# A change to a kernel

A Trainium2 kernel in raw Bass. Each change is traced through the code before it is run; then its result is given, and at the end why.

## The inputs

From the reference program:

~~~python
kernel_name = 'mk_vit_tower_d1_tok_img1024_r4_b50127'
~~~

The reference program's inputs, by name, type and shape:

~~~text
x: float32 [64, 3, 96, 96]
L0_tok_W: float32 [256, 768]
L0_tok_b: float32 [256]
L0_tok_class_token: float32 [1, 1, 256]
L0_tok_pos_embedding: float32 [1, 37, 256]
L0_attn_Wq: float32 [256, 256]
L0_attn_bq: float32 [256]
L0_attn_Wk: float32 [256, 256]
L0_attn_bk: float32 [256]
L0_attn_Wv: float32 [256, 256]
L0_attn_bv: float32 [256]
L0_attn_Wo: float32 [256, 256]
L0_attn_bo: float32 [256]
L0_attn_R: float32 [16, 16]
L0_ffn_rms_w: float32 [256]
L0_ffn_gate_w: float32 [8, 256]
L0_ffn_W1: float32 [8, 256, 1024]
L0_ffn_b1: float32 [8, 1024]
L0_ffn_W2: float32 [8, 1024, 256]
L0_ffn_b2: float32 [8, 256]
~~~

## The kernel

This version passes the check below. Parts that the changes do not touch are left out, as marked.

~~~python
from contextlib import ExitStack
import concourse.bass as bass
from concourse import mybir
F32 = mybir.dt.float32
F32R = mybir.dt.float32r
I32 = mybir.dt.int32
ALU = mybir.AluOpType
ACT = mybir.ActivationFunctionType
AX = mybir.AxisListType
P = 128
IMGS, N = 64, 37
T = IMGS * N
NT = -(-T // P)
D = 256
KD = D // P
PIX = 768
KP = PIX // P
HD = 16
GI = 8
NG = IMGS // GI
GC = GI * N
SL = 64
NE, FF = 8, 1024
KF = FF // P
NS = (T + NE * (P - 1)) // P
LN_EPS, RMS_EPS, Z_EPS = 1e-5, 1e-6, 1e-8
KB = 1024
def pipeline(eng, n, skew, body, first=None, by=2, start=0):
    lo = first or (skew + 1 + by) // by * by
    hi = n // by * by
    for i in range(start, lo):
        body(i, i % by)
    with eng.Fori(lo // by, hi // by) as j:
        for u in range(by):
            body(by * j + u, u)
    for i in range(hi, n + skew):
        body(i, i % by)
def inside(i, n):
    return not isinstance(i, int) or 0 <= i < n
def after(eng, sem, count):
    if not isinstance(count, int) or count > 0:
        eng.wait_ge(sem, count)
def settle(eng, sem, count, settled, value):
    if not isinstance(count, int):
        eng.wait_ge(settled, value)
    eng.wait_ge(sem, count)
def vit_kernel(nc, xin, w_all, Rm, tok_b, cls_tok, pos, small_d, bo, W1, b1, W2, b2, consts, ids, out):
    with ExitStack() as ctx:
        def at(name, shape, dt, offset):
            return nc.alloc_sbuf_tensor_at(name, shape, dt, offset=offset)
        def sem(name):
            return ctx.enter_context(nc.semaphore(name))
        arena_bytes = 212832
        base = -(-nc.sbuf_base // 32) * 32
        ctx.enter_context(nc.sbuf_tensor("arena", [P, arena_bytes // 4], F32))
        class Region:
            def __init__(self, start, end):
                self.at, self.end = start, end
            def put(self, name, shape, dt):
                size = 4
                for s in shape[1:]:
                    size *= s
                size = -(-size // 32) * 32
                t = at(name, shape, dt, base + self.at)
                self.at += size
                assert self.at <= self.end, (name, self.at, self.end)
                return t
        EB = 4 * (KD * FF + KF * D)
        wff = at("wff", [P, NE, KD * FF + KF * D], F32, base)
        WEMB = KP * D
        WQKV = 3 * KD * D
# ... lines 72 to 82 left out
        s_sb = mid.put("s_sb", [P, KD, GC], F32)
# ... lines 84 to 95 left out
        top = Region(top0, arena_bytes)
        cst = top.put("cst", [P, 5 * P + 2], F32)
        ident, mask = cst[:, 0:P], cst[:, P:2 * P]
        upper, ones = cst[:, 2 * P:3 * P], cst[:, 3 * P:4 * P]
        iota = cst[:, 4 * P:5 * P]
        valid = cst[:, 5 * P:5 * P + 1]
# ... lines 102 to 104 left out
        rms_c = small[:, 3 * KD:4 * KD]
        gate_sb = small[:, 4 * KD:].rearrange("p (k e) -> p k e", k=KD)
        eps_ln = top.put("eps_ln", [P, 1], F32)
        eps_n = top.put("eps_n", [P, 1], F32)
        eps_z = top.put("eps_z", [P, 1], F32)
        gate_rms = top.put("gate_rms", [P, KD, NE], F32)
        unit = top.put("unit", [P, NE * NT], F32)
        mr = top.put("mr", [P, NT, 2], F32)
        std = top.put("std", [P, 2], F32)
        rstd = top.put("rstd", [P, 2], F32)
        mvt = [top.put(f"mvt{p}", [P, 2], F32) for p in range(2)]
        bn = [top.put(f"bn{p}", [P, 6], F32) for p in range(2)]
        gidx = top.put("gidx", [P, NS], I32)
# ... lines 118 to 135 left out
        blk = ph2.put("blk", [P, P], F32)
        r_hi = ph2.put("r_hi", [P, P], F32R)
        r_lo = ph2.put("r_lo", [P, P], F32R)
        q_hi = ph2.put("q_hi", [P, KD, GC], F32R)
# ... lines 140 to 143 left out
        s_q = ph2.put("s_q", [P, KD, GC], F32)
# ... lines 145 to 148 left out
        ones_r = work.put("ones_r", [P, P], F32R)
# ... lines 150 to 160 left out
        g_tok = [late3.put(f"g_tok{p}", [P, D], F32) for p in range(2)]
        gT = [late3.put(f"gT{p}", [P, KD, P], F32) for p in range(2)]
        R = NE * NT
        rw = Region(work_start, arena_bytes)
        sp_hot = rw.put("sp_hot", [P, NT, P], F32R)
        rr = Region(h_start, bias_start)
        onehot = rw.put("onehot", [P, NE, NT], F32)
        rt1 = rw.put("rt1", [P, NE, NT], F32)
        rt2 = rw.put("rt2", [P, NE, NT], F32)
        tot = rw.put("tot", [P, NE, NT], F32)
        mx = rw.put("mx", [P, NT], F32)
        t19 = [t19_0, t19_1, t19_2] + [rw.put(f"t19_{i}", [P, NT], F32) for i in range(3, 6)]
        slot_i = rw.put("slot_i", [P, NT], I32)
# ... lines 174 to 191 left out
        bank = [ctx.enter_context(nc.psum_tensor(f"bank{i}", [P, 2, 512], F32)) for i in range(4)]
        def bk(i):
            return bank[i // 2][:, i % 2, :]
        rows_d = nc.dram_tensor("rows_scratch", [NT * P, D + 2], F32).ap()
# ... lines 196 to 208 left out
        ).split():
            s[name] = sem(name)
        S = type("S", (), s)
        x_in = [S.x_in0, S.x_in1, S.x_in2, S.x_in3]
        row_in, o_saved = [S.row_in0, S.row_in1], [S.o_saved0, S.o_saved1]
        block = ctx.enter_context(nc.Block())
        PIECES = [1, 2, NT - 3, NT - 2]
        def piece(wq, wo, c):
            return wq[:, c, :, :].rearrange("p k d -> p (k d)") if c < 3 else wo[:].rearrange("p k d -> p (k d)")
        CST = 16 * 5
        WO_BANK = (0, 1, 5, 6)
        HB = KP // 2
        @block.sync
        def _(sp):
            def load_x(i, p):
                after(sp, S.x_lo_ready, 2 * (i - 3))
                sp.dma_start(x_raw[p][:], xin[bass.ds(i, 1)].rearrange("a p k t -> (a p) k t")
                             if not isinstance(i, int) else xin[i]).then_inc(x_in[p], 16)
            wh = HB * D
            sp.dma_start(w_raw[:, 0:wh], w_all[:, 0:wh]).then_inc(S.w_in0, 16)
            load_x(0, 0)
            sp.dma_start(w_raw[:, wh:WEMB], w_all[:, wh:WEMB]).then_inc(S.w_in1, 16)
            for o in (0, 64):
                sp.dma_start(tab_raw[o:o + N, :], pos[0]).then_inc(S.tab_in, 16)
                sp.dma_start(tab_add[o:o + 1, :], cls_tok[0]).then_inc(S.tab_in, 16)
                sp.dma_start(tab_add[o + 1:o + N, :], tok_b[None, :].broadcast_to([N - 1, D])).then_inc(S.tab_in, 16)
            load_x(1, 1)
            load_x(2, 2)
            sp.dma_start(cst[:], consts).then_inc(S.cst_in, 16)
            load_x(3, 3)
            sp.dma_start(small[:], small_d).then_inc(S.cst_in, 16)
            sp.dma_start(id1[:], ids).then_inc(S.cst_in, 16)
            for o in (0, 64):
                sp.dma_start(bo_raw[o:o + 1, :], bo[None, :]).then_inc(S.cst_in, 16)
            sp.dma_start(w_raw[:, WEMB:], w_all[:, WEMB:]).then_inc(S.w_rest_in, 16)
            sp.wait_ge(S.rbd_zero, 1)
            for h in range(P // HD):
                sp.dma_start(rbd_raw[h * HD:(h + 1) * HD, h * HD:(h + 1) * HD], Rm).then_inc(S.r_in, 16)
            with sp.Fori(1, NT // 4) as j:
                for p in range(4):
# ... lines 249 to 251 left out
            def load_expert(e, done):
                sp.dma_start(wff[:, e, 0:KD * FF].rearrange("p (k f) -> p k f", k=KD),
                             W1[e].rearrange("(k p) f -> p k f", p=P)).then_inc(done, 16)
                sp.dma_start(wff[:, e, KD * FF:].rearrange("p (k d) -> p k d", k=KF),
                             W2[e].rearrange("(k p) d -> p k d", p=P)).then_inc(done, 16)
# ... lines 257 to 259 left out
            load_expert(5, S.wff_in)
            sp.wait_ge(S.out_ready, NG)
            for e in range(2, 5):
                load_expert(e, S.wff_in)
            pair = NE // 4
            for c in range(5):
# ... lines 266 to 269 left out
                if c < 4:
                    sp.dma_start(b1_bc[:, c * pair:(c + 1) * pair, :],
                                 b1[None, c * pair:(c + 1) * pair].broadcast_to([P, pair, FF])).then_inc(S.bias_in, 16)
            sp.wait_ge(S.g_ready, NT)
            sp.dma_start(rows_d[:, D:].rearrange("(i p) d -> p i d", p=P), mr[:]).then_inc(S.mr_saved, 16)
            sp.dma_start(b2_bc[:], b2[None].broadcast_to([P, NE, D])).then_inc(S.bias_in, 16)
            sp.wait_ge(S.logits_mm, NT)
            for e in range(6, NE):
# ... lines 278 to 289 left out
            def body(i, p):
                for h in range(2):
                    settle(pool, S.x_hi_ready, 2 * i + h + 1, S.cst_in, CST)
                    after(pool, S.emb_mm if h else S.emb_half, i - 1)
                    ks = slice(h * HB, h * HB + HB)
                    nc.gpsimd.tensor_tensor(x_lo[p % 2][:, ks, :], x_raw[p][:, ks, :], x_hi[p % 2][:, ks, :].bitcast(F32),
                                            ALU.subtract).then_inc(S.x_lo_ready, 1)
# ... lines 297 to 300 left out
            def low_out(i, p):
                settle(pool, S.oh_ready, i + 1, S.cst_in, CST)
                after(pool, S.wo_mm, i - 3)
                nc.gpsimd.tensor_tensor(ol[p][:], outT[:, :, bass.ds(i * P, P)], oh[p][:].bitcast(F32),
                                        ALU.subtract).then_inc(S.ol_ready, 1)
# ... lines 306 to 312 left out
            def gather(t, p):
                pool.wait_ge(S.gather_table, 1)
                after(pool, S.x_ready, t - 1)
                after(pool, S.row_copied, t - 1)
                after(pool, row_in[p], 16 * (t // 2))
                nc.gpsimd.tensor_copy(gi[p][:], gidx[:, bass.ds(t, 1)]).then_inc(S.gi_ready, 1)
                pool.wait_ge(S.gi_ready, t + 1)
                nc.gpsimd.tensor_tensor(spare[:], spare[:], spare[:], ALU.add)
                nc.gpsimd.indirect_dma_start(
                    row[p][:], None, rows_d, bass.IndirectOffsetOnAxis(ap=gi[p][:, 0:1], axis=0)
                ).then_inc(row_in[p], 16)
            def scatter(t, p):
                if isinstance(t, int):
                    pool.wait_ge(S.tables, 1)
                settle(pool, S.o_ready, t + 1, S.tables, 1)
                after(pool, o_saved[p], 16 * (t // 2))
                nc.gpsimd.tensor_copy(si[p][:], sidx[:, bass.ds(t, 1)]).then_inc(S.si_ready, 1)
                pool.wait_ge(S.si_ready, t + 1)
                nc.gpsimd.tensor_tensor(spare[:], spare[:], spare[:], ALU.add)
                nc.gpsimd.indirect_dma_start(
                    out_rows, bass.IndirectOffsetOnAxis(ap=si[p][:, 0:1], axis=0), o_sb[p][:], None,
                    bounds_check=T - 1, oob_is_err=False).then_inc(o_saved[p], 16)
            def body4(t, p):
                if inside(t, NS):
                    gather(t, p)
                if inside(t - 3, NS):
                    scatter(t - 3, 1 - p)
# ... lines 340 to 343 left out
        def _(act):
            def w_half(h):
                act.wait_ge(S.w_in1 if h else S.w_in0, 16)
                nc.scalar.copy(wemb_hi[:, h * HB:(h + 1) * HB, :].rearrange("p k d -> p (k d)"),
                               w_raw[:, h * HB * D:(h + 1) * HB * D]).then_inc(S.w_emb_hi, 1)
            w_half(0)
            def body(i, p):
                if inside(i, NT):
                    act.wait_ge(x_in[p], 16 * (i // 4 + 1))
                    for h in range(2):
                        after(act, S.emb_mm if h else S.emb_half, i - 1)
                        ks = slice(HB, KP + 1) if h else slice(0, HB)
                        nc.scalar.copy(x_hi[p % 2][:, ks, :], x_raw[p][:, ks, :]).then_inc(S.x_hi_ready, 1)
                    if isinstance(i, int) and i == 0:
                        w_half(1)
                    if isinstance(i, int) and i == 1:
                        act.wait_ge(S.zeroed, 5)
                j = i - 2
                if inside(j, NT):
                    act.wait_ge(S.var_ready, j + 1)
                    nc.scalar.activation(std[:, p % 2:p % 2 + 1], mvt[p % 2][:, 1:2], ACT.Sqrt,
                                         bias=eps_ln[:, 0:1]).then_inc(S.std_ready, 1)
                j = i - 3
                if inside(j, NT):
                    act.wait_ge(S.xhat_T, j + 1)
                    nc.scalar.copy(xn_hi[:, :, bass.ds(j * P, P)],
                                   bk(3 - p % 2)[:, 0:D].rearrange("p (k t) -> p k t", k=KD)).then_inc(S.xn_hi_ready, 1)
                if isinstance(i, int) and i in PIECES:
                    act.wait_ge(S.w_rest_in, 16)
                    c = PIECES.index(i)
                    nc.scalar.copy(piece(wq_hi, wo_hi, c), w_raw[:, WEMB + c * KD * D:WEMB + (c + 1) * KD * D]).then_inc(S.w_hi, 1)
                    if c == 3:
                        act.wait_ge(S.r_in, 16 * (P // HD))
                        nc.scalar.mul(r_hi[:], rbd_raw[:], 0.25).then_inc(S.w_hi, 1)
            pipeline(act, NT, 3, body, 4, 4)
            def proj(g, mm, pair, hi, hi_ready, sq, sq_ready, bias_row, free):
                act.wait_ge(mm, g + 1)
                after(act, free, g)
                for m in range(KD):
                    ins = nc.scalar.activation(hi[:, m, :], bank[pair][:, m, 0:GC], ACT.Identity,
                                               bias=b_c[:, bias_row, m:m + 1])
                ins.then_inc(hi_ready, 1)
                for m in range(KD):
                    ins = nc.scalar.activation(sq[:, m, :], bank[pair][:, m, 0:GC], ACT.Square,
                                               bias=b_c[:, bias_row, m:m + 1])
                ins.then_inc(sq_ready, 1)
            def pairs(g, js):
                for j in js:
                    act.wait_ge(S.pair_T, 4 * g + j + 1)
                    after(act, S.kv_mm, 4 * g + j - 1)
                    nc.scalar.copy(kv_t[j % 2][:], bk(6 + j % 2)).then_inc(S.pair_ready, 1)
            def residual(i, p):
                q = p % 2
                if inside(i, NT):
                    after(act, S.wo_mm, i - 3)
                    nc.scalar.copy(oh[p][:], outT[:, :, bass.ds(i * P, P)]).then_inc(S.oh_ready, 1)
                j = i - 2
                if inside(j, NT):
                    act.wait_ge(S.h2_bn, j + 1)
                    nc.scalar.copy(h_tok[:, bass.ds(j, 1), :].rearrange("p a d -> p (a d)"),
                                   bk(WO_BANK[(p + 2) % 4])[:, 0:D]).then_inc(S.h2_kept, 1)
                    act.wait_ge(S.h2_mv, j + 1)
                    nc.scalar.activation(std[:, q:q + 1], mvt[q][:, 1:2], ACT.Sqrt, bias=eps_n[:, 0:1],
                                         scale=1.0 + RMS_EPS).then_inc(S.h2_std, 1)
                j = i - 3
                if inside(j, NT):
                    act.wait_ge(S.gT_mm, j + 1)
                    nc.scalar.copy(gT[1 - q][:].rearrange("p k t -> p (k t)"), bk(3 - q)[:, 0:D]).then_inc(S.gT_ready, 1)
            def attend(i, p):
# ... lines 413 to 416 left out
                    residual(1, 1)
                if inside(h, NG):
                    act.wait_ge(S.s_mm, h + 1)
                    after(act, S.out_ready, h)
                    nc.scalar.activation(s_sb[:], bank[3][:, :, 0:GC], ACT.Identity, bias=eps_z[:, 0:1],
                                         scale=-2.0 * HD).then_inc(S.s_copied, 1)
                    pairs(h, (0, 1))
                if inside(g, NG):
                    proj(g, S.q_mm, 0, q_hi, S.q_hi_ready, s_q, S.sq_ready, 0, S.fq_mm)
                    proj(g, S.k_mm, 1, k_hi, S.k_hi_ready, s_k, S.sk_ready, 1, S.fk_mm)
                if inside(h, NG):
                    pairs(h, (2, 3))
                if inside(g, NG):
                    act.wait_ge(S.fq_mm, g + 1)
                    after(act, S.o_mm, g - 1)
                    nc.scalar.activation(qp[p][:], bank[0][:, :, 0:GC], ACT.Exp).then_inc(S.qp_ready, 1)
                    act.wait_ge(S.fk_mm, g + 1)
                    after(act, S.kv_mm, 4 * (g - 1))
                    nc.scalar.activation(kp[p][:, :, :, 0:N], bank[1][:, :, 0:GC].rearrange("p m (b t) -> p m b t", b=GI),
                                         ACT.Exp).then_inc(S.kp_ready, 1)
            pipeline(act, NG, 1, attend, 2)
            act.wait_ge(S.kv_mm, 4 * NG)
            act.wait_ge(S.tail_zero, 2)
            residual(2, 2)
            act.wait_ge(S.out_ready, NG)
            pipeline(act, NT, 3, residual, 4, 4, start=3)
            act.wait_ge(S.rt, 3)
            nc.scalar.activation(rt2[:], rt1[:], ACT.Exp).then_inc(S.rt_act, 1)
            def body4(i, p):
                q = 1 - p
# ... lines 447 to 451 left out
                def silu(t):
                    if inside(t, NS):
                        act.wait_ge(S.pre_act, t + 1)
                        nc.scalar.activation(act_f[p][:], act_f[p][:], ACT.Silu).then_inc(S.act_ready, 1)
                def rows(t):
                    if inside(t, NS):
                        act.wait_ge(S.x_T, t + 1)
                        after(act, S.s1_mm, t - 1)
                        for k in range(KD):
                            ins = nc.scalar.mul(xT[q][:, k, :], bk(6)[:, k * P:(k + 1) * P], rms_c[:, k:k + 1])
                        ins.then_inc(S.xT_ready, 1)
# ... lines 463 to 471 left out
        def _(dve):
            V = nc.vector
# ... lines 474 to 485 left out
            dve.wait_ge(S.tab_done, 1)
            V.tensor_copy(tab[0:N, :], tab_raw[0:N, :])
            V.tensor_copy(tab_tmp[64:64 + N, :], tab_raw[64:64 + N, :]).then_inc(S.tab_hi, 1)
            dve.wait_ge(S.tab_hi, 1)
            V.tensor_tensor(tab[64:64 + N, :], tab_raw[64:64 + N, :], tab_tmp[64:64 + N, :].bitcast(F32),
                            ALU.subtract).then_inc(S.tab_done, 1)
            dve.wait_ge(S.cst_in, CST)
            V.tensor_scalar(blk[:], mask, -0.5 / HD, None, ALU.mult).then_inc(S.blk_done, 1)
            V.tensor_tensor(gate_rms[:], gate_sb, rms_c[:, :, None].broadcast_to([P, KD, NE]), ALU.mult).then_inc(S.gate_done, 1)
            def body(i, p):
                j = i - 1
                if inside(j, NT):
                    dve.wait_ge(S.emb_mm, j + 1)
                    V.tensor_copy(h_tok[:, bass.ds(j, 1), :].rearrange("p a d -> p (a d)"),
                                  bk(1 - p)[:, 0:D]).then_inc(S.h_ready, 1)
                    V.bn_stats(bn[1 - p][:], bk(1 - p)[:, 0:D]).then_inc(S.bn_done, 1)
                    settle(dve, S.bn_done, j + 1, S.cst_in, CST)
                    V.bn_aggr(mvt[1 - p][:], bn[1 - p][:]).then_inc(S.var_ready, 1)
                j = i - 2
                if inside(j, NT):
                    dve.wait_ge(S.std_ready, j + 1)
                    V.reciprocal(rstd[:, p:p + 1], std[:, p:p + 1]).then_inc(S.rstd_ready, 1)
                    dve.wait_ge(S.rstd_ready, j + 1)
                    dve.wait_ge(S.h_ready, j + 1)
                    after(dve, S.xhat_T, j - 1)
                    V.tensor_scalar(xhat[p][:], h_tok[:, bass.ds(j, 1), :].rearrange("p a d -> p (a d)"),
                                    mvt[p][:, 0:1], rstd[:, p:p + 1],
                                    ALU.subtract, ALU.mult).then_inc(S.xhat_ready, 1)
                j = i - 3
                if inside(j, NT):
                    dve.wait_ge(S.xn_hi_ready, j + 1)
                    V.tensor_tensor(xn_lo[:, :, bass.ds(j * P, P)],
                                    bk(3 - p)[:, 0:D].rearrange("p (k t) -> p k t", k=KD),
                                    xn_hi[:, :, bass.ds(j * P, P)].bitcast(F32), ALU.subtract).then_inc(S.xn_lo_ready, 1)
                if isinstance(i, int) and i - 1 in PIECES:
                    c = PIECES.index(i - 1)
                    dve.wait_ge(S.w_hi, c + 1)
                    V.tensor_tensor(piece(wq_lo, wo_lo, c), w_raw[:, WEMB + c * KD * D:WEMB + (c + 1) * KD * D],
                                    piece(wq_hi, wo_hi, c).bitcast(F32), ALU.subtract).then_inc(S.w_split, 1)
                    if c == 3:
                        dve.wait_ge(S.w_hi, 5)
                        V.scalar_tensor_tensor(r_lo[:], rbd_raw[:], 0.25, r_hi[:].bitcast(F32), ALU.mult,
                                               ALU.subtract).then_inc(S.w_split, 1)
            pipeline(dve, NT, 3, lambda i, p: body(i, p % 2), 4, 4)
            V.tensor_copy(ones_r[:], ones)
            V.memset(bo_split[:].bitcast(F32), 0.0).then_inc(S.bo_hi, 1)
            dve.wait_ge(S.bo_hi, 1)
            V.tensor_copy(bo_split[0:1, :], bo_raw[0:1, :])
            V.tensor_copy(bo_tmp[64:65, :], bo_raw[64:65, :]).then_inc(S.bo_hi, 1)
            dve.wait_ge(S.bo_hi, 2)
            V.tensor_tensor(bo_split[64:65, :], bo_raw[64:65, :], bo_tmp[64:65, :].bitcast(F32),
                            ALU.subtract).then_inc(S.bo_ready, 1)
            def low_part(g, pair, bias_row, hi, hi_ready, other, lo, lo_ready, free):
                dve.wait_ge(hi_ready, g + 1)
                dve.wait_ge(other, g + 1)
                after(dve, free, g)
                for m in range(KD):
                    ins = V.scalar_tensor_tensor(lo[:, m, :], bank[pair][:, m, 0:GC], b_c[:, bias_row, m:m + 1],
                                                 hi[:, m, :].bitcast(F32), ALU.add, ALU.subtract)
                ins.then_inc(lo_ready, 1)
            def mask_kv(g, p, half_i):
                dve.wait_ge(S.kv_mm, 4 * g + 2 * half_i + 2)
                after(dve, S.o_mm, g)
                for u in range(2):
                    ins = V.tensor_tensor(kv_sb[:, half_i, u, :].rearrange("p (a c) -> p a c", a=4),
                                          bk(4 + u).rearrange("p (a c) -> p a c", a=4),
                                          mask[:, None, :].broadcast_to([P, 4, P]), ALU.mult)
                ins.then_inc(S.kv_ready, 1)
            def attend(i, p):
                g, h = i, i - 1
                if inside(h, NG):
                    dve.wait_ge(S.s_copied, h + 1)
                    V.reciprocal(s_sb[:], s_sb[:]).then_inc(S.z_ready, 1)
                if inside(g, NG):
                    dve.wait_ge(S.v_mm, g + 1)
                    after(dve, S.pair_T, 4 * (g - 1))
                    for m in range(KD):
                        ins = V.tensor_scalar(vt[p][:, m, :, 0:N], bank[2][:, m, 0:GC].rearrange("p (b t) -> p b t", b=GI), b_c[:, 2, m:m + 1], None, ALU.add)
                    ins.then_inc(S.v_ready, 1)
                    low_part(g, 0, 0, q_hi, S.q_hi_ready, S.sq_ready, q_lo, S.q_lo_ready, S.fq_mm)
                if inside(h, NG):
                    mask_kv(h, 1 - p, 0)
                if inside(g, NG):
                    low_part(g, 1, 1, k_hi, S.k_hi_ready, S.sk_ready, k_lo, S.k_lo_ready, S.fk_mm)
                if inside(h, NG):
                    mask_kv(h, 1 - p, 1)
                    dve.wait_ge(S.z_ready, h + 1)
                    dve.wait_ge(S.o_mm, h + 1)
                    V.tensor_tensor(outT[:, :, bass.ds(h * GC, GC)], bank[2][:, :, 0:GC], s_sb[:],
                                    ALU.mult).then_inc(S.out_ready, 1)
            dve.wait_ge(S.tail_zero, 2)
            pipeline(dve, NG, 1, attend, 2)
            def stats(i, p):
# ... lines 579 to 586 left out
                if inside(j, NT):
                    dve.wait_ge(S.h2_std, j + 1)
                    V.reciprocal(mvt[q][:, 1:2], std[:, q:q + 1]).then_inc(S.h2_rstd, 1)
                    dve.wait_ge(S.h2_kept, j + 1)
                    dve.wait_ge(S.h2_rstd, j + 1)
                    V.tensor_copy(mr[:, bass.ds(j, 1), :].rearrange("p a s -> p (a s)"), mvt[q][:])
                    after(dve, S.gT_mm, j - 1)
                    V.tensor_scalar(g_tok[q][:], h_tok[:, bass.ds(j, 1), :].rearrange("p a d -> p (a d)"),
                                    mvt[q][:, 0:1], mvt[q][:, 1:2],
                                    ALU.subtract, ALU.mult).then_inc(S.g_ready, 1)
            pipeline(dve, NT, 2, stats, 4, 4)
            def it(x):
                return x[:, None, :].broadcast_to([P, NE, NT])
            def ex(x):
                return x[:, :, None].broadcast_to([P, NE, NT])
            tiles_last = "p e i -> p i e"
            flat = "p e i -> p (e i)"
            done = {}
            def r(name, ins):
                done[name] = len(done) + 1
                ins.then_inc(S.rt, 1)
            def need(name):
                dve.wait_ge(S.rt, done[name])
            dve.wait_ge(S.logits_mm, NT)
            logit = bk(4)[:, 0:R]
            logit_ei = logit.rearrange("p (i e) -> p e i", e=NE)
            r("max", V.tensor_reduce(mx[:], logit.rearrange("p (i e) -> p i e", e=NE), AX.X, ALU.max))
            need("max")
            r("is_max", V.tensor_tensor(onehot[:], logit_ei, it(mx), ALU.is_equal))
            r("below", V.tensor_tensor(rt1[:], logit_ei, it(mx), ALU.subtract))
            prio = iota[:, NE:0:-1]
            need("is_max")
            r("prio", V.tensor_tensor(onehot[:], onehot[:], ex(prio), ALU.mult))
            need("prio")
            r("first", V.tensor_reduce(t19[0][:], onehot[:].rearrange(tiles_last), AX.X, ALU.max))
            need("first")
            r("onehot", V.tensor_tensor(onehot[:], it(t19[0]), ex(prio), ALU.is_equal))
            need("onehot")
            r("valid", V.tensor_scalar(onehot[:, :, NT - 1], onehot[:, :, NT - 1], valid, None, ALU.mult))
            dve.wait_ge(S.rt_act, 1)
            r("sum", V.tensor_reduce(t19[1][:], rt2[:].rearrange(tiles_last), AX.X, ALU.add))
            dve.wait_ge(S.rt_pe, 1)
            r("tot", V.tensor_copy(tot[:].rearrange("p e i -> p (e i)"), bk(6)[:, 0:R]))
            need("sum")
            r("score", V.reciprocal(t19[1][:], t19[1][:]))
# ... lines 632 to 637 left out
            r("before", V.tensor_tensor(tot[:], rt1[:], tot[:], ALU.subtract))
# ... lines 639 to 653 left out
            r("starts", V.tensor_tensor(t8[3][:], t8[2][:], t8[1][:], ALU.subtract))
            need("starts")
            r("offset", V.scalar_tensor_tensor(t8[4][:], t8[3][:], float(P), tot[:, :, 0], ALU.mult, ALU.subtract))
            need("offset")
            r("slots", V.tensor_tensor(rt1[:], rt1[:], ex(t8[4]), ALU.add))
            need("slots")
            r("own", V.tensor_tensor(rt1[:], rt1[:], onehot[:], ALU.mult))
            need("own")
            r("slot", V.tensor_reduce(t19[3][:], rt1[:].rearrange(tiles_last), AX.X, ALU.add))
            need("slot")
            r("slot_i", V.tensor_copy(slot_i[:], t19[3][:]))
            need("slot_i")
            r("st_i", V.tensor_scalar(st_i[:], slot_i[:], 7, None, ALU.arith_shift_right))
# ... lines 667 to 673 left out
            V.tensor_tensor(st_hot[:], iota[:, None, 0:NS].broadcast_to([P, NT, NS]),
                            t19[4][:, :, None].broadcast_to([P, NT, NS]), ALU.is_equal).then_inc(S.st_hot_ready, 1)
            need("sp")
            for a, b in ((0, NT // 2), (NT // 2, NT)):
                V.tensor_tensor(sp_hot[:, a:b, :], iota[:, None, :].broadcast_to([P, b - a, P]),
                                t19[5][:, a:b, None].broadcast_to([P, b - a, P]), ALU.is_equal).then_inc(S.hot_ready, 1)
                if a == 0:
                    dve.wait_ge(S.st_hot_ready, 1)
                    V.tensor_tensor(payload[:, :, 1, :], st_hot[:], sc_hi[:].bitcast(F32)[:, :, None].broadcast_to([P, NT, NS]),
                                    ALU.mult).then_inc(S.payload_ready, 1)
            r("passed", V.tensor_tensor(cmp26[:], iota[:, 0:NS, None].broadcast_to([P, NS, NE]),
                                        t8[2][:, None, :].broadcast_to([P, NS, NE]), ALU.is_ge))
# ... lines 686 to 689 left out
            dve.wait_ge(S.hot_mm, NT)
            V.tensor_scalar(gidx[:], bk(7)[:, 0:NS], -1.0, 0.0, ALU.add, ALU.max).then_inc(S.gather_table, 1)
            r("empty", V.tensor_scalar(t26[1][:], bk(7)[:, 0:NS], 0.0, 4096.0, ALU.is_equal, ALU.mult))
            r("score_part", V.tensor_copy(t26[2][:], bk(7)[:, NS:2 * NS]))
# ... lines 694 to 697 left out
            def body4(i, p):
# ... lines 699 to 715 left out
                if inside(t, NS):
# ... lines 717 to 722 left out
                    V.scalar_tensor_tensor(o_sb[q][:], y_sb[:], slot_score[:, bass.ds(t, 1)], h2c[q][:],
                                           ALU.mult, ALU.add).then_inc(S.o_ready, 1)
                t = i - 1
                if inside(t, NS):
# ... lines 727 to 729 left out
                if inside(i, NS):
                    dve.wait_ge(row_in[p], 16 * (i // 2 + 1))
                    after(dve, S.x_T, i - 1)
                    V.tensor_scalar(x_sb[p][:], row[p][:, 0:D], row[p][:, D:D + 1], row[p][:, D + 1:D + 2],
                                    ALU.subtract, ALU.mult).then_inc(S.x_ready, 1)
            dve.wait_ge(S.tables, 1)
            pipeline(dve, NS, 3, body4)
        @block.tensor
        def _(pe):
            def mm(o, lhsT, rhs, first, last):
                return nc.tensor.matmul(o, lhsT, rhs, start=first, stop=last, skip_group_check=True)
            def mm3(o, w, x, first, last):
                mm(o, w[1], x[0], first, False)
                mm(o, w[0], x[1], False, False)
                return mm(o, w[0], x[0], False, last)
            def project(g, which, pair):
                for m in range(KD):
                    for k in range(KD):
                        ins = mm3(bank[pair][:, m, 0:GC],
                                  (wq_hi[:, which, k, m * P:(m + 1) * P], wq_lo[:, which, k, m * P:(m + 1) * P]),
                                  (xn_hi[:, k, bass.ds(g * GC, GC)], xn_lo[:, k, bass.ds(g * GC, GC)]),
                                  k == 0, k == KD - 1)
                return ins
            def stage1(i, p):
                if inside(i, NT):
# ... lines 755 to 763 left out
                        if k == HB - 1:
                            ins.then_inc(S.emb_half, 1)
                    if isinstance(i, int) and i == 0:
                        pe.wait_ge(S.tab_done, 2)
                    mm(bk(p)[:, 0:D], x_hi[p][:, KP, :], tab[:], False, True).then_inc(S.emb_mm, 1)
                if isinstance(i, int) and i == NT:
                    pe.wait_ge(S.w_split, 5)
                    pe.wait_ge(S.xn_lo_ready, -(-GC // P))
                    project(0, 2, 2).then_inc(S.v_mm, 1)
                j = i - 2
                if inside(j, NT):
                    pe.wait_ge(S.xhat_ready, j + 1)
                    after(pe, S.xn_lo_ready, j - 1)
                    for k in range(KD):
                        ins = nc.tensor.transpose(bk(2 + p)[:, k * P:(k + 1) * P], xhat[p][:, k * P:(k + 1) * P], ident)
                    ins.then_inc(S.xhat_T, 1)
            pipeline(pe, NT, 2, stage1)
            def feature(g, pair, hi, lo, sq):
                for m in range(KD):
                    mm3(bank[pair][:, m, 0:GC], (r_hi[:], r_lo[:]), (hi[:, m, :], lo[:, m, :]), True, False)
                    ins = mm(bank[pair][:, m, 0:GC], blk[:], sq[:, m, :], False, True)
                return ins
            def pair_T(g, p, j):
                pe.wait_ge(S.kp_ready, g + 1)
                pe.wait_ge(S.v_ready, g + 1)
                after(pe, S.pair_ready, 4 * g + j - 1)
                if j < 2:
                    pe.wait_ge(S.s_copied, g + 1)
                o = bk(6 + j % 2)
                for c, buf in enumerate((vt[p], kp[p])):
                    for m in range(KD):
                        ins = nc.tensor.transpose(o[:, (2 * c + m) * P:(2 * c + m + 1) * P], buf[:, m, 2 * j:2 * j + 2, :].rearrange("p b t -> p (b t)"),
                                                  ident)
                ins.then_inc(S.pair_T, 1)
            def pair_kv(g, j):
                pe.wait_ge(S.pair_ready, 4 * g + j + 1)
                if j == 2:
                    pe.wait_ge(S.kv_ready, 2 * g + 1)
                for u in range(2):
                    for m in range(KD):
                        ins = mm(bk(4 + u)[:, ((j % 2) * 2 + m) * P:((j % 2) * 2 + m + 1) * P],
                                 kv_t[j % 2][64 * u:64 * u + N, (2 + m) * P:(3 + m) * P],
                                 kv_t[j % 2][64 * u:64 * u + N, m * P:(m + 1) * P], True, True)
                ins.then_inc(S.kv_mm, 1)
            def residual(i, p):
                q = p % 2
                if inside(i, NT):
                    after(pe, S.h2_kept, i - 3)
                    o = bk(WO_BANK[p])[:, 0:D]
                    mm(o, ident, h_tok[:, bass.ds(i, 1), :].rearrange("p a d -> p (a d)"), True, False)
                    mm(o, ones_r[:], bo_split[:], False, False)
                    pe.wait_ge(S.ol_ready, i + 1)
                    for m in range(KD):
                        ins = mm3(o, (oh[p][:, m, :], ol[p][:, m, :]), (wo_hi[:, m, :], wo_lo[:, m, :]),
                                  False, m == KD - 1)
                    ins.then_inc(S.wo_mm, 1)
                j = i - 2
                if inside(j, NT):
                    pe.wait_ge(S.g_ready, j + 1)
                    after(pe, S.gT_ready, j - 1)
                    for k in range(KD):
                        ins = nc.tensor.transpose(bk(2 + q)[:, k * P:(k + 1) * P], g_tok[q][:, k * P:(k + 1) * P], ident)
                    ins.then_inc(S.gT_mm, 1)
                j = i - 3
                if inside(j, NT):
                    pe.wait_ge(S.gT_ready, j + 1)
                    for k in range(KD):
                        ins = mm(bk(4)[:, bass.ds(j * NE, NE)], gT[1 - q][:, k, :], gate_rms[:, k, :], k == 0, k == KD - 1)
                    ins.then_inc(S.logits_mm, 1)
            def attend(i, p):
                g, h, ph = i, i - 1, 1 - p
                if inside(h, NG):
                    pe.wait_ge(S.qp_ready, h + 1)
                    after(pe, S.pair_ready, 4 * h)
                    for m in range(KD):
                        ins = mm(bk(6 + m)[:, 0:GC], blk[:], qp[ph][:, m, :], True, True)
                    ins.then_inc(S.s_mm, 1)
                if isinstance(i, int) and i == NG:
                    pe.wait_ge(S.bo_ready, 1)
                    residual(0, 0)
                if inside(g, NG) and not (isinstance(g, int) and g == 0):
                    after(pe, S.out_ready, g - 1)
                    project(g, 2, 2).then_inc(S.v_mm, 1)
                if inside(h, NG):
                    pair_T(h, ph, 0)
                    pair_T(h, ph, 1)
                if inside(g, NG):
                    after(pe, S.qp_ready, g)
                    project(g, 0, 0).then_inc(S.q_mm, 1)
                    if isinstance(g, int) and g == 0:
                        pe.wait_ge(S.xn_lo_ready, NT)
                    after(pe, S.kp_ready, g)
                    project(g, 1, 1).then_inc(S.k_mm, 1)
                if inside(h, NG):
                    if inside(g, NG):
# ... lines 859 to 865 left out
                if inside(g, NG):
                    pe.wait_ge(S.q_lo_ready, g + 1)
                    feature(g, 0, q_hi, q_lo, s_q).then_inc(S.fq_mm, 1)
                if inside(h, NG):
                    pair_kv(h, 2)
# ... lines 871 to 878 left out
                    for b in range(GI):
                        for m in range(KD):
                            c = (b // 2 % 2) * 2 * P + m * P
                            ins = mm(bk(4 + m)[:, b * N:(b + 1) * N], kv_sb[:, b // 4, b % 2, c:c + P],
                                     qp[ph][:, m, b * N:(b + 1) * N], True, True)
                    ins.then_inc(S.o_mm, 1)
            pe.wait_ge(S.blk_done, 1)
            pe.wait_ge(S.bn_done, NT)
            pipeline(pe, NG, 1, attend, 2)
            pe.wait_ge(S.gate_done, 1)
            pe.wait_ge(S.out_ready, NG)
            pipeline(pe, NT, 3, residual, 4, 4, start=2)
            pe.wait_ge(S.rt, 7)
            mm(bk(5)[:, 0:R], upper, onehot[:].rearrange("p e i -> p (e i)"), True, True)
            mm(bk(6)[:, 0:R], ones, onehot[:].rearrange("p e i -> p (e i)"), True, True).then_inc(S.rt_pe, 1)
            pe.wait_ge(S.payload_ready, 1)
            pe.wait_ge(S.payload_pool, 2)
            for i in range(NT):
                if i in (0, NT // 2):
                    pe.wait_ge(S.hot_ready, 1 if i == 0 else 2)
                mm(bk(7)[:, 0:3 * NS], sp_hot[:, i, :], payload[:, i, :, :].rearrange("p c s -> p (c s)"),
                   i == 0, i == NT - 1).then_inc(S.hot_mm, 1)
            def x_T(t, p):
                pe.wait_ge(S.x_ready, t + 1)
                after(pe, S.xT_ready, t)
                for k in range(KD):
                    ins = nc.tensor.transpose(bk(6)[:, k * P:(k + 1) * P], x_sb[p][:, k * P:(k + 1) * P], ident)
                ins.then_inc(S.x_T, 1)
            def weights(e, start, n):
                return wff[:, bass.ds(e, 1), start:start + n].rearrange("p a n -> p (a n)")
            def body4(i, p):
                q = 1 - p
                def transposes(t):
                    if inside(t, NS):
                        pe.wait_ge(S.act_ready, t + 1)
                        after(pe, S.actT_a, t)
                        after(pe, S.actT_b, t)
                        for k in range(KF):
                            ins = nc.tensor.transpose(bk(4 + k // 4)[:, (k % 4) * P:(k % 4 + 1) * P],
                                                      act_f[q][:, k * P:(k + 1) * P], ident)
                        ins.then_inc(S.act_T, 1)
                def first_layer(t):
                    if inside(t, NS):
                        e = pe.value_load(e_tile[0:1, bass.ds(t, 1)], min_val=0, max_val=NE - 1)
                        if isinstance(t, int) and t == 0:
                            pe.wait_ge(S.wff_in, 16 * 2 * NE)
                        pe.wait_ge(S.xT_ready, t + 1)
                        after(pe, S.pre_act, t - 1)
                        for f in range(2):
                            for k in range(KD):
                                ins = mm(bank[p][:, f, :], xT[p][:, k, :], weights(e, k * FF + f * 512, 512),
                                         k == 0, k == KD - 1)
                        ins.then_inc(S.s1_mm, 1)
# ... lines 932 to 953 left out
def kernel(**inputs):
# ... lines 955 to 958 left out
    def blocks(w):
        k, m = w.shape
        return np.ascontiguousarray(w.reshape(k // P, P, m).transpose(1, 0, 2).reshape(P, -1))
# ... lines 962 to 976 left out
    consts = np.concatenate([
        np.eye(P, dtype=f), (head[:, None] == head[None, :]).astype(f),
        (np.arange(P)[:, None] < np.arange(P)[None, :]).astype(f), np.ones((P, P), f),
        np.tile(np.arange(P, dtype=f), (P, 1)),
        np.tile((np.arange(P) < T - (NT - 1) * P).astype(f)[:, None], (1, 2))], axis=1)
# ... lines 982 to 995 left out
    args = [nc.dram_tensor(k, v.shape, mybir.dt.from_np(v.dtype), kind="ExternalInput").ap() for k, v in arrays.items()]
    out = nc.dram_tensor("out", (IMGS, N, D), F32, kind="ExternalOutput").ap()
# ... lines 998 to 1001 left out
~~~

## The check

Each version is built for the chip and then run in the instruction-level simulator with its race detector on. The run must end, and the outputs must be finite and agree with the reference within bounds. A version can fail by a data race, a semaphore race, a deadlock, NaN or inf, wrong values, a read of memory that it has not written, or a refusal by the build. The simulator fills memory that was never written with NaN and refuses most reads of bytes that still belong to an earlier tile.

## Change 1, to the kernel above

~~~diff
--- before.py
+++ after.py
@@ -108,6 +108,7 @@
         eps_n = top.put("eps_n", [P, 1], F32)
         eps_z = top.put("eps_z", [P, 1], F32)
         gate_rms = top.put("gate_rms", [P, KD, NE], F32)
+        upper_r = top.put("upper_r", [P, P], F32R)
         unit = top.put("unit", [P, NE * NT], F32)
         mr = top.put("mr", [P, NT, 2], F32)
         std = top.put("std", [P, 2], F32)
@@ -164,7 +165,8 @@
         rw = Region(work_start, arena_bytes)
         sp_hot = rw.put("sp_hot", [P, NT, P], F32R)
         rr = Region(h_start, bias_start)
-        onehot = rw.put("onehot", [P, NE, NT], F32)
+        first_max = rw.put("first_max", [P, NE, NT], F32)
+        onehot = rw.put("onehot", [P, NE, NT], F32R)
         rt1 = rw.put("rt1", [P, NE, NT], F32)
         rt2 = rw.put("rt2", [P, NE, NT], F32)
         tot = rw.put("tot", [P, NE, NT], F32)
@@ -212,7 +214,7 @@
         x_in = [S.x_in0, S.x_in1, S.x_in2, S.x_in3]
         row_in, o_saved = [S.row_in0, S.row_in1], [S.o_saved0, S.o_saved1]
         block = ctx.enter_context(nc.Block())
-        PIECES = [1, 2, NT - 3, NT - 2]
+        PIECES = {NT - 3: 2, NT - 2: 0, NT - 1: 1, NT: 3}
         def piece(wq, wo, c):
             return wq[:, c, :, :].rearrange("p k d -> p (k d)") if c < 3 else wo[:].rearrange("p k d -> p (k d)")
         CST = 16 * 5
@@ -370,7 +372,7 @@
                                    bk(3 - p % 2)[:, 0:D].rearrange("p (k t) -> p k t", k=KD)).then_inc(S.xn_hi_ready, 1)
                 if isinstance(i, int) and i in PIECES:
                     act.wait_ge(S.w_rest_in, 16)
-                    c = PIECES.index(i)
+                    c = PIECES[i]
                     nc.scalar.copy(piece(wq_hi, wo_hi, c), w_raw[:, WEMB + c * KD * D:WEMB + (c + 1) * KD * D]).then_inc(S.w_hi, 1)
                     if c == 3:
                         act.wait_ge(S.r_in, 16 * (P // HD))
@@ -420,9 +422,11 @@
                     after(act, S.out_ready, h)
                     nc.scalar.activation(s_sb[:], bank[3][:, :, 0:GC], ACT.Identity, bias=eps_z[:, 0:1],
                                          scale=-2.0 * HD).then_inc(S.s_copied, 1)
+                if inside(g, NG):
+                    proj(g, S.q_mm, 0, q_hi, S.q_hi_ready, s_q, S.sq_ready, 0, S.fq_mm)
+                if inside(h, NG):
                     pairs(h, (0, 1))
                 if inside(g, NG):
-                    proj(g, S.q_mm, 0, q_hi, S.q_hi_ready, s_q, S.sq_ready, 0, S.fq_mm)
                     proj(g, S.k_mm, 1, k_hi, S.k_hi_ready, s_k, S.sk_ready, 1, S.fk_mm)
                 if inside(h, NG):
                     pairs(h, (2, 3))
@@ -489,9 +493,6 @@
             dve.wait_ge(S.tab_hi, 1)
             V.tensor_tensor(tab[64:64 + N, :], tab_raw[64:64 + N, :], tab_tmp[64:64 + N, :].bitcast(F32),
                             ALU.subtract).then_inc(S.tab_done, 1)
-            dve.wait_ge(S.cst_in, CST)
-            V.tensor_scalar(blk[:], mask, -0.5 / HD, None, ALU.mult).then_inc(S.blk_done, 1)
-            V.tensor_tensor(gate_rms[:], gate_sb, rms_c[:, :, None].broadcast_to([P, KD, NE]), ALU.mult).then_inc(S.gate_done, 1)
             def body(i, p):
                 j = i - 1
                 if inside(j, NT):
@@ -517,9 +518,9 @@
                     V.tensor_tensor(xn_lo[:, :, bass.ds(j * P, P)],
                                     bk(3 - p)[:, 0:D].rearrange("p (k t) -> p k t", k=KD),
                                     xn_hi[:, :, bass.ds(j * P, P)].bitcast(F32), ALU.subtract).then_inc(S.xn_lo_ready, 1)
-                if isinstance(i, int) and i - 1 in PIECES:
-                    c = PIECES.index(i - 1)
-                    dve.wait_ge(S.w_hi, c + 1)
+                if isinstance(i, int) and i in PIECES:
+                    c = PIECES[i]
+                    dve.wait_ge(S.w_hi, i - (NT - 3) + 1)
                     V.tensor_tensor(piece(wq_lo, wo_lo, c), w_raw[:, WEMB + c * KD * D:WEMB + (c + 1) * KD * D],
                                     piece(wq_hi, wo_hi, c).bitcast(F32), ALU.subtract).then_inc(S.w_split, 1)
                     if c == 3:
@@ -527,6 +528,9 @@
                         V.scalar_tensor_tensor(r_lo[:], rbd_raw[:], 0.25, r_hi[:].bitcast(F32), ALU.mult,
                                                ALU.subtract).then_inc(S.w_split, 1)
             pipeline(dve, NT, 3, lambda i, p: body(i, p % 2), 4, 4)
+            V.tensor_scalar(blk[:], mask, -0.5 / HD, None, ALU.mult).then_inc(S.blk_done, 1)
+            V.tensor_tensor(gate_rms[:], gate_sb, rms_c[:, :, None].broadcast_to([P, KD, NE]), ALU.mult).then_inc(S.gate_done, 1)
+            V.tensor_copy(upper_r[:], upper)
             V.tensor_copy(ones_r[:], ones)
             V.memset(bo_split[:].bitcast(F32), 0.0).then_inc(S.bo_hi, 1)
             dve.wait_ge(S.bo_hi, 1)
@@ -555,13 +559,16 @@
                 g, h = i, i - 1
                 if inside(h, NG):
                     dve.wait_ge(S.s_copied, h + 1)
-                    V.reciprocal(s_sb[:], s_sb[:]).then_inc(S.z_ready, 1)
+                    V.reciprocal(s_sb[:, 0, :], s_sb[:, 0, :]).then_inc(S.z_ready, 1)
                 if inside(g, NG):
                     dve.wait_ge(S.v_mm, g + 1)
                     after(dve, S.pair_T, 4 * (g - 1))
                     for m in range(KD):
                         ins = V.tensor_scalar(vt[p][:, m, :, 0:N], bank[2][:, m, 0:GC].rearrange("p (b t) -> p b t", b=GI), b_c[:, 2, m:m + 1], None, ALU.add)
                     ins.then_inc(S.v_ready, 1)
+                if inside(h, NG):
+                    V.reciprocal(s_sb[:, 1, :], s_sb[:, 1, :]).then_inc(S.z_ready, 1)
+                if inside(g, NG):
                     low_part(g, 0, 0, q_hi, S.q_hi_ready, S.sq_ready, q_lo, S.q_lo_ready, S.fq_mm)
                 if inside(h, NG):
                     mask_kv(h, 1 - p, 0)
@@ -569,7 +576,7 @@
                     low_part(g, 1, 1, k_hi, S.k_hi_ready, S.sk_ready, k_lo, S.k_lo_ready, S.fk_mm)
                 if inside(h, NG):
                     mask_kv(h, 1 - p, 1)
-                    dve.wait_ge(S.z_ready, h + 1)
+                    dve.wait_ge(S.z_ready, 2 * (h + 1))
                     dve.wait_ge(S.o_mm, h + 1)
                     V.tensor_tensor(outT[:, :, bass.ds(h * GC, GC)], bank[2][:, :, 0:GC], s_sb[:],
                                     ALU.mult).then_inc(S.out_ready, 1)
@@ -612,17 +619,17 @@
             logit_ei = logit.rearrange("p (i e) -> p e i", e=NE)
             r("max", V.tensor_reduce(mx[:], logit.rearrange("p (i e) -> p i e", e=NE), AX.X, ALU.max))
             need("max")
-            r("is_max", V.tensor_tensor(onehot[:], logit_ei, it(mx), ALU.is_equal))
+            r("is_max", V.tensor_tensor(first_max[:], logit_ei, it(mx), ALU.is_equal))
             r("below", V.tensor_tensor(rt1[:], logit_ei, it(mx), ALU.subtract))
             prio = iota[:, NE:0:-1]
             need("is_max")
-            r("prio", V.tensor_tensor(onehot[:], onehot[:], ex(prio), ALU.mult))
+            r("prio", V.tensor_tensor(first_max[:], first_max[:], ex(prio), ALU.mult))
             need("prio")
-            r("first", V.tensor_reduce(t19[0][:], onehot[:].rearrange(tiles_last), AX.X, ALU.max))
+            r("first", V.tensor_reduce(t19[0][:], first_max[:].rearrange(tiles_last), AX.X, ALU.max))
             need("first")
             r("onehot", V.tensor_tensor(onehot[:], it(t19[0]), ex(prio), ALU.is_equal))
             need("onehot")
-            r("valid", V.tensor_scalar(onehot[:, :, NT - 1], onehot[:, :, NT - 1], valid, None, ALU.mult))
+            r("valid", V.tensor_scalar(onehot[:, :, NT - 1], onehot[:, :, NT - 1].bitcast(F32), valid, None, ALU.mult))
             dve.wait_ge(S.rt_act, 1)
             r("sum", V.tensor_reduce(t19[1][:], rt2[:].rearrange(tiles_last), AX.X, ALU.add))
             dve.wait_ge(S.rt_pe, 1)
@@ -657,7 +664,7 @@
             need("offset")
             r("slots", V.tensor_tensor(rt1[:], rt1[:], ex(t8[4]), ALU.add))
             need("slots")
-            r("own", V.tensor_tensor(rt1[:], rt1[:], onehot[:], ALU.mult))
+            r("own", V.tensor_tensor(rt1[:], rt1[:], onehot[:].bitcast(F32), ALU.mult))
             need("own")
             r("slot", V.tensor_reduce(t19[3][:], rt1[:].rearrange(tiles_last), AX.X, ALU.add))
             need("slot")
@@ -767,10 +774,12 @@
                         pe.wait_ge(S.tab_done, 2)
                     mm(bk(p)[:, 0:D], x_hi[p][:, KP, :], tab[:], False, True).then_inc(S.emb_mm, 1)
                 if isinstance(i, int) and i == NT:
-                    pe.wait_ge(S.w_split, 5)
+                    pe.wait_ge(S.w_split, 1)
                     pe.wait_ge(S.xn_lo_ready, -(-GC // P))
                     project(0, 2, 2).then_inc(S.v_mm, 1)
                 j = i - 2
+                if isinstance(j, int) and j == 0:
+                    pe.wait_ge(S.cst_in, CST)
                 if inside(j, NT):
                     pe.wait_ge(S.xhat_ready, j + 1)
                     after(pe, S.xn_lo_ready, j - 1)
@@ -841,15 +850,16 @@
                 if isinstance(i, int) and i == NG:
                     pe.wait_ge(S.bo_ready, 1)
                     residual(0, 0)
+                if inside(g, NG):
+                    after(pe, S.qp_ready, g)
+                    project(g, 0, 0).then_inc(S.q_mm, 1)
+                if inside(h, NG):
+                    pair_T(h, ph, 0)
+                    pair_T(h, ph, 1)
                 if inside(g, NG) and not (isinstance(g, int) and g == 0):
                     after(pe, S.out_ready, g - 1)
                     project(g, 2, 2).then_inc(S.v_mm, 1)
-                if inside(h, NG):
-                    pair_T(h, ph, 0)
-                    pair_T(h, ph, 1)
                 if inside(g, NG):
-                    after(pe, S.qp_ready, g)
-                    project(g, 0, 0).then_inc(S.q_mm, 1)
                     if isinstance(g, int) and g == 0:
                         pe.wait_ge(S.xn_lo_ready, NT)
                     after(pe, S.kp_ready, g)
@@ -882,6 +892,7 @@
                             ins = mm(bk(4 + m)[:, b * N:(b + 1) * N], kv_sb[:, b // 4, b % 2, c:c + P],
                                      qp[ph][:, m, b * N:(b + 1) * N], True, True)
                     ins.then_inc(S.o_mm, 1)
+            pe.wait_ge(S.w_split, 5)
             pe.wait_ge(S.blk_done, 1)
             pe.wait_ge(S.bn_done, NT)
             pipeline(pe, NG, 1, attend, 2)
@@ -889,8 +900,8 @@
             pe.wait_ge(S.out_ready, NG)
             pipeline(pe, NT, 3, residual, 4, 4, start=2)
             pe.wait_ge(S.rt, 7)
-            mm(bk(5)[:, 0:R], upper, onehot[:].rearrange("p e i -> p (e i)"), True, True)
-            mm(bk(6)[:, 0:R], ones, onehot[:].rearrange("p e i -> p (e i)"), True, True).then_inc(S.rt_pe, 1)
+            mm(bk(5)[:, 0:R], upper_r[:], onehot[:].rearrange("p e i -> p (e i)"), True, True)
+            mm(bk(6)[:, 0:R], ones_r[:], onehot[:].rearrange("p e i -> p (e i)"), True, True).then_inc(S.rt_pe, 1)
             pe.wait_ge(S.payload_ready, 1)
             pe.wait_ge(S.payload_pool, 2)
             for i in range(NT):
~~~

### Trace

1. The diff, hunk by hunk.
 - `upper_r` [P,P] F32R, 512 B, added in `top`; `first_max`, 608 B, added in `rw`; `onehot` becomes F32R.
 - `PIECES` becomes {16:2, 17:0, 18:1, 19:3} (T = 2368, NT = 19); ACT and DVE index it, and DVE now works at i instead of i-1.
 - ACT `attend`: the q `proj` moves before `pairs(h, (0, 1))`.
 - DVE: `cst_in` wait removed; `blk` and `gate_rms` move after the first pipeline; `upper_r` copy added.
 - DVE `attend`: reciprocal of `s_sb` split, so `z_ready` rises by 2 per group.
 - Routing: `first_max` replaces early uses of `onehot`; two bitcasts added.
 - PE: `w_split` wait 5 becomes 1 in `stage1`, with 5 before `attend`; `cst_in` wait added; q projection goes first and v projection after two `pair_T`; routing matmuls use `upper_r` and `ones_r`.

2. Do the pieces run at static indices? `pipeline(act, NT, 3, body, 4, 4)` gives lo = 4, hi = 16, static i of 0..3 and 16..21. Keys 16..19 are all static and below 22. DVE uses the same bounds. ACT raises `w_hi` to 1, 2, 3, 4, then 5 after `r_hi`. DVE waits `i - (NT - 3) + 1`, which is 1, 2, 3, 4, then `dve.wait_ge(S.w_hi, 5)`. Counts agree, and each wait names the copy of the same piece.

3. Could ACT and DVE now block each other at i = 16? ACT needs `var_ready` 15, produced by DVE at i = 15, and `xhat_T` 14, which needs `xhat_ready` 14, produced by DVE at i = 15. DVE at i = 16 needs `std_ready` 15, `xn_hi_ready` 14 and `w_hi` 1, all from ACT at i = 16 or earlier. At i = 19 ACT needs `var_ready` 18 (DVE i = 18) and `xhat_T` 17 (xhat from DVE i = 18; PE transposes at i = 18). No cycle.

4. Is `pe.wait_ge(S.w_split, 1)` enough for `project(0, 2, 2)`? That reads `wq_hi[:, 2]` and `wq_lo[:, 2]`. The first piece is c = 2, and its subtraction increments `w_split` to 1 after DVE waited for the ACT copy. DVE is the only printed producer. PE at i = 19 needs DVE through i = 16, which needs PE only through earlier steps. The other pieces and `r_lo` are covered by `pe.wait_ge(S.w_split, 5)` before `attend`.

5. What did the removed DVE `cst_in` wait protect? PE's `ident` in the transposes was ordered through `xhat_ready`. PE now has its own wait when j is the integer 0; with skew 2, lo = 4, so i = 2 is static and precedes the first transpose. On DVE, `settle(dve, S.bn_done, j + 1, S.cst_in, CST)` waits 80 whenever j is a loop value; `Fori(1, 4)` runs. So `mask`, `gate_sb`, `upper`, `ones`, `bo_raw` and `b_c` are landed before the code after the pipeline. CST counts five DMAs of 16, and the wait is for the full sum. ACT's `b_c` reads follow `q_mm`, issued after PE's wait.

6. `blk` and `gate_rms` later: PE waits `blk_done` before `attend` and `gate_done` before the residual pipeline. DVE produces both without waiting on `attend`. Closed.

7. `attend` at i = 0: PE projects q into bk0/bk1; `bn_done` NT covers DVE's reads of the embedding there (copy, then stats, on a strict FIFO per the Trainium skill's PSUM page). `xn` columns 0..295 were awaited by `xn_lo_ready` 3; k still waits for 19. v came from `stage1`.

8. A middle trip, g = 4, h = 3. PE: `qp_ready` 4, `pair_ready` 12, `s_mm` 4, then q under `qp_ready` 4, which is ACT's Exp read of bank 0 for group 3 finished. Then `pair_T` 0 and 1 need `kp_ready` 4, `v_ready` 4, `s_copied` 4, all reachable: `s_copied` needs `out_ready` 3, from DVE trip 3, whose `o_mm` 3 PE has issued. Then v under `out_ready` 3, k under `kp_ready` 4.
 ACT: `s_copied`, q `proj` (needs `q_mm` 5, issued before `pair_T`, and `fq_mm` 4), pairs, k. DVE: half reciprocal, `v_mm` 5, vt, second half, `low_part` q. Does ACT's earlier q work wait on something PE issues later? No: q_mm precedes the pair transposes. PE's later `pair_kv` waits for pairs that ACT reaches after q. Part of this PE section is left out, so its inner order is not judged. No cycle appears.

9. Last trip, i = 8: g is outside, so PE does `s_mm`, `residual(0, 0)` into bk0, `pair_T`. That order is unchanged. bk0 was last read by `qp` Exp of group 7, and `qp_ready` 8 is awaited first.

10. `s_sb` halves: both reads follow `s_copied` h+1 on the same queue. After group h the total is 2(h+1), matching `dve.wait_ge(S.z_ready, 2 * (h + 1))`: 2 at first, 16 at last. ACT rewrites `s_sb` only after `out_ready` h.

11. Routing. r-numbers remain max 1, is_max 2, below 3, prio 4, first 5, onehot 6, valid 7, so PE's 7 and ACT's 3 hold. `first_max` is written by "is_max" before "prio" and "first" read it, each under `need`. `onehot` F32R is wholly written by "onehot". Both matmuls pair F32R with F32R; values 0 and 1 with sums up to 128 stay exact, in 152 columns of one bank.

12. Is `ones_r` still intact at that point? `ones_r` comes from `work`; `rw` starts at `work_start`, and `sp_hot` takes its first 19·128·4 = 9728 B. If `ones_r` lies under `sp_hot`, the write comes after `dve.wait_ge(S.rt_pe, 1)`, which the `ones_r` matmul raises. If it lay under `first_max` to `mx`, it would be overwritten before use. The start of `work` is left out, so its offset is not settled; it is put before the `late3` tiles. `upper_r` sits in `top`, and its DVE copy precedes the increments to `rt` on a strict FIFO.

13. Space: `top` grows 512 B and `rw` 608 B. The region starts and remaining puts are left out, so the total cannot be formed.

14. Weighing: every printed count, order and dtype closes. The riskiest new access is the `ones_r` read in routing, closed against `sp_hot` by the `rt_pe` wait; its offset and the space assertion remain the residual risks. The forecast is a pass.

Verdict before the run: it passes the check (chance of passing: 72 in 100).

### Result

The version passed the check.

## Why change 1 passed

A near version failed with a data race:

~~~text
RaceCondition: Single-core race (core 0)
READ(cst_74) without proper synchronization with prior op WRITE(cst_74) that updates cst_in to 16, but this READ only waited on cst_in >= 0. The prior op is SDMA packets on HWDGE queue of SP (qSPDynamicHW) engines 0,1,2,3,4,5,6,7,8,9,10,11,12,13,14,15 (#11 on engine 0).
Prior Instruction I-197 :  SP DMACopy out=[dt.float32@cst_74_set:[[642, 128], [1, 642]]] in=[dt.float32@consts_set:[[642, 128], [1, 642]]] queue=qSPDynamicHW mode=Copy oob_is_err=True cce_op=AluOpType.bypass single_packet=False ant_dge_precooked=True  update:S[cst_in]+=16
[cut]
~~~

From that version to this one:

~~~diff
--- before.py
+++ after.py
@@ -779,4 +779,6 @@
                     project(0, 2, 2).then_inc(S.v_mm, 1)
                 j = i - 2
+                if isinstance(j, int) and j == 0:
+                    pe.wait_ge(S.cst_in, CST)
                 if inside(j, NT):
                     pe.wait_ge(S.xhat_ready, j + 1)
~~~

The place most open to breakage is the constants table on PE. The kernel before change 1 ran `dve.wait_ge(S.cst_in, CST)` ahead of DVE's first pipeline, so every `xhat_ready` that PE waited on came after the DMA of `cst`, and the transposes' `ident` (`cst[:, 0:P]`) was ordered through it.

The change removes that wait and moves `blk` and `gate_rms` behind the pipeline. DVE's remaining wait in its first pipeline, in `settle(dve, S.bn_done, j + 1, S.cst_in, CST)`, fires only for loop values of j. DVE's static trips 0 to 3 therefore raise `xhat_ready` for j = 0 and 1 with no wait on `cst_in`.

The near version lacks only PE's `if isinstance(j, int) and j == 0: pe.wait_ge(S.cst_in, CST)`. Its message reports a read of `cst_74` that waited on `cst_in >= 0` against the SP DMA. The reader is not named; likely it is PE's transpose at i = 2.

The two lines put 80, five DMAs of 16, before PE's first transpose. The deciding rule comes from the code and the message: a wait that reached PE through another engine's semaphore must be restated when removed, where nothing else orders PE's read. The Trainium skill adds that only the full DMA count shows the data landed.

On a chip. No chip run of this version is shown, and a pass in the simulator leaves that open.

The trace in hindsight. The forecast was right. Step 5 decided it: it saw that `ident` had been "ordered through `xhat_ready`" and that PE's own wait at i = 2 replaces that. Step 4 is false in "PE at i = 19 needs DVE through i = 16": that holds for the projection's `w_split` 1, but the same trip then waits `xhat_ready` 18, which DVE raises at i = 19; no cycle follows, since before that increment DVE needs from PE only `xhat_T` 16 and `emb_mm` 19, both raised before PE's i = 19. Step 12 goes too far in "under `first_max` to `mx`": `tot` lies in that range, and its first printed write comes only after `dve.wait_ge(S.rt_pe, 1)`. The remaining counts hold. Steps 8, 12 and 13 rested partly on left-out lines; the pass settles, for the simulator and build, the inner order of PE's `attend`, the offset of `ones_r` and the space.

To carry over. When a semaphore wait is removed from one engine, find the other engines whose reads were ordered through that engine's later increments, and check the static first trips apart from the loop, since a `settle` that waits only on loop values does not cover them.
